# A change to a kernel

A Trainium2 kernel in raw Bass. Each change is traced through the code before it is run; then its result is given, and at the end why.

## The inputs

The reference program's inputs, by name, type and shape:

~~~text
x: float32 [128, 32, 128]
ctx_1024: float32 [128, 257, 128]
mask_BxSxS2_ik1: int32 [128, 32, 257]
L0_xattn_Wq: float32 [128, 128]
L0_xattn_bq: float32 [128]
L0_xattn_Wk: float32 [128, 128]
L0_xattn_bk: float32 [128]
L0_xattn_Wv: float32 [128, 128]
L0_xattn_bv: float32 [128]
L0_xattn_Wo: float32 [128, 128]
L0_xattn_bo: float32 [128]
L0_attn_w_q: float32 [128, 128]
L0_attn_w_k: float32 [128, 32]
L0_attn_w_v: float32 [128, 32]
L0_attn_w_o: float32 [128, 128]
L0_ffn_Wg: float32 [128, 8]
L0_ffn_W1: float32 [8, 128, 256]
L0_ffn_W2: float32 [8, 256, 128]
~~~

## The kernel

This version passes the check below. Parts that the changes do not touch are left out, as marked.

~~~python
from contextlib import ExitStack
import itertools
import numpy as np
import concourse.bass as bass
from concourse import mybir
F32 = mybir.dt.float32
I32 = mybir.dt.int32
F32R = mybir.dt.float32r
BF16 = mybir.dt.bfloat16
ALU = mybir.AluOpType
ACT = mybir.ActivationFunctionType
AX_X = mybir.AxisListType.X
P = 128
HD = 8
NG = 4
SQ = 32
# ... lines 17 to 19 left out
DENSE = 12
# ... lines 21 to 54 left out
def perceiver_block(nc, x, ctx_in, mask, Wq, bq, Wk, bk, Wv, bv, Wo, bo,
# ... lines 56 to 60 left out
    NT = T // P
# ... lines 62 to 70 left out
    LATE = DENSE // 4
    assert NT == DENSE + SORTED
    with ExitStack() as ctx:
        def sb(name, shape, dt=F32):
            return ctx.enter_context(nc.sbuf_tensor(name, shape, dt))
        def sem(name):
            return ctx.enter_context(nc.semaphore(name))
        banks01 = [ctx.enter_context(nc.psum_tensor(f"bank{i}", [P, 512], F32)) for i in range(2)]
        EB = ctx.enter_context(nc.psum_tensor("energy", [P, NG, 512], F32))
        banks67 = [ctx.enter_context(nc.psum_tensor(f"bank{i}", [P, 512], F32)) for i in (6, 7)]
        psum = [banks01[0][:, :], banks01[1][:, :]] + [EB[:, k, :] for k in range(NG)] \
# ... lines 82 to 98 left out
        qbias = sb("qbias", [P, 1])
        ones1 = sb("ones1", [1, P])
        sw_q = sb("sw_q", [P, P])
        sw_k = sb("sw_k", [P, NG * HD])
        sw_v = sb("sw_v", [P, NG * HD])
        sw_vg = sb("sw_vg", [P, NG, NG * HD])
        sw_o = sb("sw_o", [P, P])
        wqk = sb("wqk", [P, 4, P])
        wg_s = sb("wg_s", [P, E])
        X = sb("X", [P, NT, P])
        QT = sb("QT", [P, T])
        OT = sb("OT", [P, T])
        stats = sb("stats", [P, NT, 6])
        mv = sb("mv", [P, NT, 2])
        std = sb("std", [P, NT])
        rstd = sb("rstd", [P, NT])
        shift = sb("shift", [P, NT])
        mv2 = sb("mv2", [P, NT, 2])
        std2 = sb("std2", [P, NT])
        rstd2 = sb("rstd2", [P, NT])
        wlog = sb("wlog", [P, 2 * 8])
        STAT = sb("STAT", [P, NT, BT, 2, NG])
        ML = sb("ML", [P, NT], I32)
        MLB = sb("MLB", [P, NT])
        VL = sb("VL", [P, P])
        xn = sb("xn", [P, 2, 4, P])
        xg = sb("xg", [P, 2, 512])
        XV = sb("XV", [P, 4, 2, P])
        xt = XV[:, :, 0, :]
        KB = sb("KB", [P, 4, BT, NG, SQ])
        zero_row = sb("zero_row", [P, P])
        warm = sb("warm", [1, 1])
        thr = sb("thr", [P, 1], I32)
        sort_c = sb("sort_c", [P, 2 * P + 2 * SORTED + SLOTS + 45 + 8 * SORTED])
        fill = sb("fill", [P, ROW])
        before_s, ones_s = sort_c[:, 0:P], sort_c[:, P:2 * P]
        start_s, tile_s, token_s, digit_s, reset_s = (
            sort_c[:, 2 * P + a:2 * P + z] for a, z in itertools.pairwise(itertools.accumulate(
                (0, SORTED, SLOTS, SORTED, 45, 8 * SORTED))))
        cross = ExitStack()
        def sbc(name, shape, dt=F32):
            return cross.enter_context(nc.sbuf_tensor(name, shape, dt))
        KLT = sbc("KLT", [P, NB])
        KLB = sbc("KLB", [P, NB, 16])
        DIFF = sbc("DIFF", [P, 2, 4, NT, NG])
        MIN = sbc("MIN", [P, 4, NT, NG])
        TOTAL = sbc("TOTAL", [P, 4, NT, NG])
        COEF = sbc("COEF", [P, 2, NT, 4 * NG])
        VLT = sbc("VLT", [P, NT, P])
        OC = sbc("OC", [P, 2, BT * P])
        CX = sbc("CX", [P, 4, 2, KEYS // 32, 32])
        MK = sbc("MK", [P, 4, 2, KEYS], I32)
        MZ = sbc("MZ", [P, 4, 2, KEYS], BF16)
        CT = sbc("CT", [P, 2, 2 * KEYS])
        KS = sbc("KS", [P, 2, 2 * KEYS])
        VT = sbc("VT", [P, 4, 2 * KEYS])
        QB = sbc("QB", [P, 2, BT, 4, SQ])
        PR = sbc("PR", [P, BT, NG, KEYS])
        PT = sbc("PT", [P, 2, 2, NG, KEYS])
        cross.close()
        W1H = sb("W1H", [P, E, F], F32R)
        W1L = sb("W1L", [P, E, F], F32R)
        XH = sb("XH", [P, DENSE * P], F32R)
        XL = sb("XL", [P, DENSE * P], F32R)
        PAY = sb("PAY", [P, SORTED, ROW])
        QKR = sb("QKR", [P, 4, 2, P])
        QD = sb("QD", [P, 4, BT, 4, SQ])
        SP = sb("SP", [P, 4, BT, P])
        TQ = sb("TQ", [P, 4, 4, P])
        SX = sb("SX", [P, 4, 16, SQ])
        smx = sb("smx", [P, 4, 16])
        ssum = sb("ssum", [P, 4, 16])
        sinv = sb("sinv", [P, 4, 16])
        SO = sb("SO", [P, 4, P])
        w1_s = sb("w1_s", [P, E, F])
        w2_s = sb("w2_s", [P, E, FC, P])
        XSL = sb("XSL", [P, SLOTS - SORTED, ROW])
        GROUPS = [0, 2, 6, 13, SORTED, SLOTS]
        def row(t):
            return PAY[:, t, :] if t < SORTED else XSL[:, t - SORTED, :]
        def group_of(t):
            return sum(t >= g for g in GROUPS[1:])
        WAVES = [0, 8, 16, SLOTS]
        added = [0] * 16 + [E] * 16 + [12] * 8 + [16] * 8 + [20] * 8 + [24] * 8
        def kilobyte(k):
            return QT[:, k * F:(k + 1) * F] if k < 16 else OT[:, (k - 16) * F:(k - 15) * F] if k < 32 else \
                (KB, QD, SX, SP)[(k - 32) // 8][:, (k % 8) // 2][
                    (slice(None),) + ((slice(2 * (k % 2), 2 * (k % 2) + 2),) if k < 48 or k >= 56 else
                                      (slice(8 * (k % 2), 8 * (k % 2) + 8),))]
        def expert_w1(t):
            w = kilobyte(2 * t)
            return w if t < 16 else w.rearrange("p b g q -> p (b g q)") if t < 24 else w.rearrange("p n k -> p (n k)")
# ... lines 191 to 196 stand in the diff
        HST = xg[:, :, :].rearrange("p a c -> p (a c)")[:, 0:3 * F].rearrange("p (t f) -> p t f", t=3)
        CNT, CUM, FULL = (QKR[:, k, :, :].rearrange("p a t -> p (a t)")[:, 0:E * SORTED]
                          .rearrange("p (e i) -> p e i", e=E) for k in (0, 2, 3))
        TILES = sb("TILES", [P, 3, E])
        SLOTF = sb("SLOTF", [P, SORTED])
        SLOT = sb("SLOT", [P, SORTED], I32)
        PAST = sb("PAST", [1, SLOTS, E])
        OWNF = sb("OWNF", [1, SLOTS])
        OWN = sb("OWN", [1, SLOTS], I32)
        SPREAD = TQ
        RTO = xg
        OTP = SX
        ELAST = DIFF[:, 1, :, :, :]
        CLAST = xt[:, 0, :]
        CLT = xt[:, 1, :]
        v_last = nc.dram_tensor("v_last", (NB, P), F32, kind="Internal").ap()
        rows_in = nc.dram_tensor("rows_in", (SLOTS * P, ROW), F32, kind="Internal").ap()
        assert NB == P
        PRB = sb("PRB", [P, NT, E])
        rmx = sb("rmx", [P, NT])
        PRT = sb("PRT", [P, HALVES, P])
        assert HALVES == 2
        cmp_, GT, EQ, PFX = (QKR[:, k, :, :] for k in range(4))
        cnt = sb("cnt", [P, 3])
        trial = sb("trial", [P, 3], I32)
        trial_next = sb("trial_next", [P, 3], I32)
        digits = sb("digits", [P, 15, 3], I32)
        above = sb("above", [P, 3])
# ... lines 225 to 234 left out
        KEPT = [[OT[:, e * 512:(e + 1) * 512] for e in range(E)],
                [(KB if e < 4 else QD)[:, e % 4, :, :, :].rearrange("p b h q -> p (b h q)") for e in range(E)],
                [(SX if e < 4 else SP)[:, e % 4, :, :].rearrange("p b k -> p (b k)") for e in range(E)]]
# ... lines 238 to 320 left out
        a_s = sem("a_s")
        a_mx = sem("a_mx")
# ... lines 323 to 337 left out
        r_xn = sem("r_xn")
        r_tr = sem("r_tr")
        r_xt = sem("r_xt")
        r_xh = sem("r_xh")
# ... lines 342 to 359 left out
        f_keep = sem("f_keep")
# ... lines 361 to 382 left out
        def wait_reuse(eng, s, v):
            if not (isinstance(v, int) and v <= 0):
                eng.wait_ge(s, v)
# ... lines 386 to 397 left out
        def pipeline(eng, stages, n, width, lags):
            def step(t, j):
                for lag, body in stages:
                    if not isinstance(t, int) or 0 <= t - lag < n:
                        body(t - lag, (j - lag) % width)
            fill = width * ((lags + width - 1) // width + 1)
            for t in range(fill):
                step(t, t % width)
            if n // width - 1 > fill // width:
                with eng.Fori(fill // width, n // width - 1) as i:
                    for j in range(width):
                        step(i * width + j, j)
            for t in range(max(fill, n - width), n + lags):
                step(t, t % width)
# ... lines 412 to 421 left out
        N_S = 16 * (len(small_s) + 1 + NG)
        @block.sync
        def _(sp):
# ... lines 425 to 448 left out
            for g in range(NG):
                sp.dma_start(sw_o[g * 32:(g + 1) * 32, :],
                             w_o.rearrange("(k g d) c -> g k d c", k=NG, g=4)[g]).then_inc(ld_s, 16)
# ... lines 452 to 488 left out
            for g in range(LATE):
                sp.wait_ge(f_late, (g + 1) * (4 * E))
                store(g)
            sp.wait_ge(st_out, 16 * LATE)
            sp.wait_ge(st_row, 16 * SLOTS)
        @block.scalar
        def _(act):
            act.dma_start(CLAST, ctx_in[:, KC * P, :]).then_inc(ld_last, 16)
            for dst, src in small_q:
                act.dma_start(dst[:, :], src).then_inc(ld_q, 16)
            for j, bvec in enumerate((bq, bk, bv)):
                act.dma_start(bias[:, j:j + 1], bvec.rearrange("(c a) -> c a", a=1)).then_inc(ld_q, 16)
            act.dma_start(brow[:, :], bo.rearrange("(a c) -> a c", a=1)).then_inc(ld_q, 16)
            act.wait_ge(warm_ok, 1)
            GX = NT // NLX // 4
            def root(q):
                act.wait_ge(n0_std, q + 1)
                part = std[:, q * 4 * GX:(q + 1) * 4 * GX]
                nc.scalar.activation(part, part, ACT.Sqrt).then_inc(n0_rstd, 1)
            def evac_x(u, h):
                act.wait_ge(n0_tr, u + 1)
                wait_reuse(act, n0_q, u - 1)
                nc.scalar.activation(xg[:, h, :], psum[7 if h else 1], ACT.Copy).then_inc(n0_xt, 1)
            def evac_q(u, h):
                act.wait_ge(n0_q, u + 1)
                nc.scalar.activation(QT[:, bass.ds(u * 512, 512)], psum[2 + h][:, :], ACT.Identity,
                                     bias=qbias[:, :], scale=-SCALE).then_inc(n0_qt, 1)
            root(0)
            root(1)
            for u in range(NT // 4 - 1):
                if u == 2:
                    root(2)
                if u == 4:
                    root(3)
                    nc.scalar.activation(warm[:, :], warm[:, :], ACT.Exp)
                evac_x(u, u % 2)
                if u == 1:
                    act.wait_ge(n0_bias, 1)
                if u:
                    evac_q(u - 1, (u - 1) % 2)
            def evac_k(i, r):
                p, k, t = pair(i, r)
                act.wait_ge(pe_k, p + 1)
                wait_reuse(act, pe_s, p - 1)
                nc.scalar.activation(KS[:, k % 2, :], psum[0][:, :], ACT.Identity, bias=bias[:, 1:2])\
                    .then_inc(ev_k, 1)
            def evac_values(i, r):
                p, k, t = pair(i, r)
                act.wait_ge(pe_v, p + 1)
                wait_reuse(act, pe_o, 2 * p - 6)
                nc.scalar.activation(VT[:, k, :], psum[6], ACT.Copy).then_inc(ev_w, 1)
            def exponents(i, r, g):
                p, k, t = pair(i, r)
                act.wait_ge(dve_min, 4 * p + (g + 1))
                for e in range(2):
                    b = 2 * (k % 2) + e
                    nc.scalar.activation(PR[:, b, g, :], EB[:, g, e * KEYS:(e + 1) * KEYS], ACT.Exp,
                                         bias=STAT[:, bass.ds(t, 1), b, 1, g:g + 1].rearrange("p a g -> p (a g)"),
                                         scale=-1.0,
                                         accum_out=STAT[:, bass.ds(t, 1), b, 0, g:g + 1]
                                         .rearrange("p a g -> p (a g)")).then_inc(act_exp, 1)
            def step(i, r):
                p, k, t = pair(i, r)
                start = isinstance(p, int)
                if not (start and not 1 <= p < NP - 1):
                    evac_k(i, r + 1)
                if not (start and p < 1):
                    evac_values(i, r)
                for g in range(NG):
# ... lines 558 to 564 left out
            act.wait_ge(vl_ok, 1)
            act.dma_start(v_last, VL[:, :]).then_inc(st_vl, 16)
            step_range(act, step)
            act.wait_ge(m_diff, 4)
            nc.scalar.activation(DIFF[:, :, :, :, :], DIFF[:, :, :, :, :], ACT.Exp).then_inc(m_exp, 1)
            def spread(u, j):
                if u % 2 == 0:
                    act.wait_ge(m_coef, u + 1)
                wait_reuse(act, pe_ra, u - 1)
                nc.scalar.activation(SPREAD[:, j, :, :].rearrange("p i (h d) -> p (i h) d", d=HD),
                                     COEF[:, 0, 4 * u:4 * u + 4, :].rearrange("p i (h a) -> p (i h) a", a=1)
                                     .broadcast_to([P, 64, HD]), ACT.Copy).then_inc(act_spread, 1)
            def evac_inverse(u, j):
                act.wait_ge(pe_ra, u + 1)
                wait_reuse(act, pool_t1, u - 1)
                nc.scalar.activation(RTO[:, j, :], psum[6 + j][:, :], ACT.Copy).then_inc(act_r, 1)
            for u in range(NT // 4 + 1):
                if u == 4:
                    act.wait_ge(lg_tr, 1)
                    nc.scalar.activation(SO[:, 0, :], psum[4][:, 0:P], ACT.Copy).then_inc(lg_wo, 1)
                if u == 6:
                    act.wait_ge(lg_pe, 1)
                    nc.scalar.activation(wlog[:, :], psum[5][:, 0:2 * E], ACT.Copy).then_inc(lg_w, 1)
                if u < NT // 4:
                    spread(u, u % 2)
                if u:
                    evac_inverse(u - 1, (u - 1) % 2)
            act.wait_ge(ld_ffn, 32)
            nc.scalar.activation(W1H[:, :, :], w1_s[:, :, :], ACT.Copy).then_inc(w1_h, 1)
            act.wait_ge(n1_std, 1)
            nc.scalar.activation(std[:, :], std[:, :], ACT.Sqrt).then_inc(n1_rstd, 1)
            nc.scalar.activation(warm[:, :], warm[:, :], ACT.Exp)
            def centre(t, j):
                wait_reuse(act, a_tr, t - 3)
                nc.scalar.activation(xn[:, 0, j, :], X[:, bass.ds(t, 1), :].rearrange("p a c -> p (a c)"), ACT.Identity,
                                     bias=shift[:, bass.ds(t, 1)], scale=rstd[:, bass.ds(t, 1)]).then_inc(a_xn, 1)
            def evac_xv(t, j):
                if static(t) and t == 0:
                    act.wait_ge(a_tr, 1)
                else:
                    act.wait_ge(a_v, t)
                wait_reuse(act, a_o, t - 4)
                parts = slice(0, 1) if static(t) and t == 0 else slice(0, 2)
                nc.scalar.activation(XV[:, j, parts, :],
                                     psum[0][:, 0:2 * P].rearrange("p (a c) -> p a c", a=2)[:, parts, :], ACT.Copy)\
                    .then_inc(a_xt, 1)
            def evac_last_values(t, j):
                if static(t) and t == NT - 1:
                    act.wait_ge(a_v, NT)
                    act.wait_ge(a_o, NT - 4)
                    nc.scalar.activation(XV[:, NT % 4, 1, :], psum[0][:, P:2 * P], ACT.Copy).then_inc(a_xt, 1)
            def exp_scores(t, j):
                act.wait_ge(a_sx, t + 1)
                nc.scalar.activation(SX[:, j, :, :], SX[:, j, :, :], ACT.Exp, scale=SCALE).then_inc(a_ex, 1)
            def evac_probs(t, j):
                act.wait_ge(a_pt, t + 1)
                wait_reuse(act, a_o, t - 3)
                nc.scalar.activation(SP[:, j, :, :].rearrange("p b k -> p (b k)"), psum[6][:, :],
                                     ACT.Copy).then_inc(a_sp, 1)
            def evac_o(t, j):
                act.wait_ge(a_o, t + 1)
                wait_reuse(act, a_wo, t - 3)
# ... lines 627 to 644 stand in the diff
                for j in range(FC):
                    act.wait_ge(f_h, u * FC + (j + 1))
                    if j == 0 and not (isinstance(u, int) and u < 2):
                        act.wait_ge(f_y, u - 1)
                    nc.scalar.activation(HT[e % 2][j], psum[2 * (e % 2) + j][:, :], ACT.Gelu)\
                        .then_inc(f_g, 1)
            def keep(i, e):
                act.wait_ge(f_y, i * E + e + 1)
                nc.scalar.activation(KEPT[i][e], psum[4 + e % 2][:, :], ACT.Copy).then_inc(f_keep, 1)
            for u in range(LATE * E):
# ... lines 655 to 660 stand in the diff
                wait_reuse(act, s_h, t - 2)
                nc.scalar.activation(XST[:, t % 3, :], psum[6 + t % 2][:, 0:P], ACT.Copy).then_inc(s_xt, 1)
            def gelu_rows(t):
                act.wait_ge(s_h, t + 1)
                wait_reuse(act, s_y, t - 2)
                nc.scalar.activation(HST[:, t % 3, :], psum[t % 4][:, 0:F], ACT.Gelu).then_inc(s_g, 1)
            for t in range(SLOTS + 1):
                if t < SLOTS:
                    evac_rows(t)
                if t:
                    gelu_rows(t - 1)
        @block.gpsimd
        def _(pool):
            nc.gpsimd.memset(warm[:, :], 0.0).then_inc(warm_ok, 1)
            nc.gpsimd.memset(ones1[:, :], 1.0).then_inc(ones_ok, 1)
            nc.gpsimd.memset(zero_row[:, :], 0.0)
            nc.gpsimd.memset(fill[:, 0:ROW - 1], 0.0).then_inc(fill_ok, 1)
            nc.gpsimd.memset(fill[:, ROW - 1:ROW].bitcast(I32), NOWHERE).then_inc(fill_ok, 1)
            nc.gpsimd.memset(sw_vg[:, :, :], 0.0).then_inc(zero_ok, 1)
            def norm_queries(u, h):
                if u % 2 == 0:
                    pool.wait_ge(n0_inv, u // 2 + 1)
                wait_reuse(pool, n0_tr, u - 1)
                for j in (2, 3):
                    t = u * 4 + j
                    nc.gpsimd.tensor_scalar(xn[:, h, j, :], X[:, t, :], mv[:, t:t + 1, 0], rstd[:, t:t + 1],
                                            ALU.subtract, ALU.mult).then_inc(n0_xp, 1)
            def queries_by_head(t, k, first):
# ... lines 689 to 741 left out
            qv = sw_q[:, :].rearrange("p (k g a f) -> p k g a f", k=NG, g=4, a=2)
            kv = sw_k[:, :].rearrange("p (k g a f) -> p k g a f", k=NG, g=1, a=2)
            for a in range(2):
                for w, s in ((0, a), (1, 1 - a)):
                    nc.gpsimd.tensor_copy(
                        wqk[:, w, :].rearrange("p (g k a f) -> p k g a f", k=NG, g=4, a=2)[:, :, :, a, :],
                        qv[:, :, :, s, :]).then_inc(wqk_ok, 1)
                    nc.gpsimd.tensor_copy(
                        wqk[:, 2 + w, :].rearrange("p (g k a f) -> p k g a f", k=NG, g=4, a=2)[:, :, :, a, :],
                        kv[:, :, :, s, :].broadcast_to([P, NG, 4, 4])).then_inc(wqk_ok, 1)
            for g in range(NG):
# ... lines 753 to 765 left out
            def coefficients(c):
                cs = slice(8 * c, 8 * c + 8)
                pool.wait_ge(m_inv, c + 1)
                for w in range(2):
                    nc.gpsimd.tensor_tensor(COEF[:, w, cs, :].rearrange("p i (g k) -> p k i g", g=NG),
# ... lines 771 to 789 left out
                        coefficients(u // 2)
                    last_values(u, u % 2)
                if u:
                    weigh_out(u - 1, (u - 1) % 2)
            pool.wait_ge(w1_h, 1)
            nc.gpsimd.tensor_tensor(W1L[:, :, :], w1_s[:, :, :], W1H[:, :, :], ALU.subtract).then_inc(w1_l, 1)
            def rotate(t, j):
                pool.wait_ge(a_tq, 2 * t + 2)
                wait_reuse(pool, a_s, t - 3)
                nc.gpsimd.tensor_tensor(QKR[:, j, :, :], TQ[:, j, 0::2, :], TQ[:, j, 1::2, :], ALU.add)\
                    .then_inc(a_qk, 1)
            def spread_keys(t, j):
                pool.wait_ge(a_qk, t + 1)
                nc.gpsimd.tensor_tensor(
                    KB[:, j, :, :, :],
                    QKR[:, j, 1, :].rearrange("p (b a q) -> p b a q", b=BT, a=1).broadcast_to([P, BT, NG, SQ]),
                    headmask[:, :].rearrange("p (a h c) -> p a h c", a=1, c=1).broadcast_to([P, BT, NG, SQ]),
                    ALU.mult).then_inc(a_kb, 1)
            def normalise_probs(t, j):
                pool.wait_ge(a_inv, t + 1)
                nc.gpsimd.tensor_tensor(
                    SX[:, j, :, :], SX[:, j, :, :],
                    sinv[:, j, :].rearrange("p (n a) -> p n a", a=1).broadcast_to([P, 16, SQ]),
                    ALU.mult).then_inc(a_pn, 1)
            pipeline(pool, [(2, rotate), (4, normalise_probs), (2, spread_keys)], NT, 4, 6)
            def input_rest(u, h):
                pool.wait_ge(r_xh, u + 1)
                nc.gpsimd.tensor_tensor(XL[:, bass.ds(u * 512, 512)], xg[:, h, :],
                                        XH[:, bass.ds(u * 512, 512)], ALU.subtract).then_inc(r_xl, 1)
# ... lines 819 to 832 stand in the diff
            pool.wait_ge(ld_s, N_S)
            nc.gpsimd.tensor_copy(PAY[:, :, ROW - 1].bitcast(I32), token_s).then_inc(pay_x, 1)
            pool.wait_ge(pay_x, 2)
            pool.wait_ge(filled, 16)
            pool.wait_ge(r_pn, SORTED)
            pool.wait_ge(s_gate, 1)
            pool.wait_ge(s_slot, 1)
            for i in range(SORTED):
                nc.gpsimd.indirect_dma_start(rows_in[:, :], bass.IndirectOffsetOnAxis(SLOT[:, i:i + 1], 0),
                                             PAY[:, i, :], None).then_inc(sent, 16)
            for t in range(SLOTS):
                pool.wait_ge(ld_row[group_of(t)], 16)
                pool.wait_ge(s_f, t + 1)
                nc.gpsimd.indirect_dma_start(
                    out.rearrange("b s d -> (b s) d"),
                    bass.IndirectOffsetOnAxis(row(t)[:, ROW - 1:ROW].bitcast(I32), 0),
                    row(t)[:, P:2 * P], None, bounds_check=T - 1, oob_is_err=False).then_inc(st_row, 16)
        @block.tensor
        def _(pe):
            pe.wait_ge(ld_q, N_Q)
            pe.wait_ge(ld_last, 16)
            tr(psum[6][:, 0:P], CLAST).then_inc(pe_clt, 1)
            mm(psum[4][0:1, 0:P], bias[:, 2:3], wo_s[:, :]).then_inc(brow_pe, 1)
            pe.wait_ge(ones_ok, 1)
            pe.wait_ge(brow_ok, 1)
            mm(psum[5][:, 0:P], ones1[0:1, :], brow[0:1, :]).then_inc(brow_all, 1)
            def turn_norm(u, h):
                wait_reuse(pe, n0_xt, u - 1)
                for j in range(4):
                    pe.wait_ge(n0_xp if j >= 2 else n0_xn, 2 * u + (j % 2 + 1))
                    last = tr(psum[7 if h else 1][:, j * P:(j + 1) * P], xn[:, h, j, :])
                last.then_inc(n0_tr, 1)
            def queries(u, h):
# ... lines 866 to 882 left out
            def energies(i, r):
# ... lines 884 to 886 left out
                for g in range(NG):
                    rows = slice(32 * g, 32 * g + 32)
                    mm(EB[:, g, :], SEL_Q[rows, :], MZ[rows, k, :, :].rearrange("p e k -> p (e k)"), stop=False)
# ... lines 890 to 892 left out
                for e in range(2):
                    for g in range(NG):
                        rows = slice(32 * g, 32 * g + 32)
                        cols = slice(e * KEYS, (e + 1) * KEYS)
                        last = mm(EB[:, g, cols],
# ... lines 898 to 911 left out
            def attend(i, r):
# ... lines 913 to 916 left out
                for e in range(2):
                    b = 2 * (k % 2) + e
                    for j in range(KC):
                        for g in range(NG):
# ... lines 921 to 973 left out
            for k in range(4):
                for b in range(BT):
                    last = mm(psum[2 + k][32 * b:32 * b + 32, 0:NT * 2 * NG],
# ... lines 977 to 1018 left out
            pe.wait_ge(wqk_ok, 9 + NG)
            pe.wait_ge(ld_s, N_S)
            pe.wait_ge(dve_x1, NT // 4)
            def turn_x(t, j):
                pe.wait_ge(a_xn, t + 1)
                wait_reuse(pe, a_xt, t)
                tr(psum[0][:, 0:P], xn[:, 0, j, :]).then_inc(a_tr, 1)
# ... lines 1026 to 1032 left out
            def self_values(t, j):
                wait_reuse(pe, a_xt, t + 1)
                for b in range(BT):
                    for g in range(NG):
# ... lines 1037 to 1043 left out
            def scores(t, j):
                for b in range(BT):
                    for h in range(4):
                        rows = slice(32 * h, 32 * h + 32)
                        last = mm(EB[32 * b:32 * b + 32, h, 0:P],
                                  QKR[rows, j, 0, b * SQ:(b + 1) * SQ],
                                  KB[rows, j, b, :, :].rearrange("p g k -> p (g k)"))
                last.then_inc(a_s, 1)
            def turn_probs(t, j):
                pe.wait_ge(a_pn, t + 1)
                wait_reuse(pe, a_sp, t)
                for b in range(BT):
                    last = tr(psum[6][:, b * P:(b + 1) * P],
                              SX[:, j, 4 * b:4 * b + 4, :].rearrange("p n k -> p (n k)"))
                last.then_inc(a_pt, 1)
            def weigh_values(t, j):
                pe.wait_ge(a_sp, t + 1)
                pe.wait_ge(a_xt, t + 2)
                wait_reuse(pe, a_x2, t)
                for b in range(BT):
                    for g in range(4):
                        last = mm(psum[7][32 * g:32 * g + 32, b * SQ:(b + 1) * SQ],
                                  XV[:, (j + 1) % 4, 1, b * SQ:(b + 1) * SQ],
                                  SP[:, j, g, b * SQ:(b + 1) * SQ])
                last.then_inc(a_o, 1)
            def project_out(t, j):
                pe.wait_ge(a_so, t + 1)
                mm(psum[7][:, bass.ds(2 * P + t * E, E)], SO[:, j, :], wlog[:, 0:E])
                mm(psum[7][:, P:2 * P], SO[:, j, :], sw_o[:, :]).then_inc(a_wo, 1)
            pipeline(pe, [(3, await_scores), (6, project_out), (3, scores), (1, project), (0, turn_x), (5, weigh_values),
                          (1, self_values), (4, turn_probs)], NT, 4, 6)
# ... lines 1075 to 1080 stand in the diff
                    pe.wait_ge(r_xn, 4 * u + (j + 1))
                    last = tr(psum[4 + u % 2][:, j * P:(j + 1) * P], xn[:, u % 2, j, :])
                last.then_inc(r_tr, 1)
            def first_of_group(i):
                pe.wait_ge(r_xl, i + 1)
                if i == 0:
                    pe.wait_ge(ld_ffn, 32)
                    pe.wait_ge(w1_l, 1)
                    pe.wait_ge(r_lg, 1)
            def hidden(i, e, between):
                u = i * E + e
                if e == 0:
                    first_of_group(i)
                for j in range(FC):
                    if not (isinstance(u, int) and u < 2):
                        pe.wait_ge(f_g, (u - 2) * FC + (j + 1))
                    for k, (w_part, x_part) in enumerate(((W1H, XL), (W1L, XH), (W1H, XH))):
                        last = mm(psum[2 * (e % 2) + j][:, :], w_part[:, e, j * P:(j + 1) * P],
                                  x_part[:, bass.ds(i * 512, 512)], start=(k == 0), stop=(k == 2))
                    last.then_inc(f_h, 1)
                    between()
# ... lines 1102 to 1111 stand in the diff
                                  w2_s[:, e, j, :], start=(j == 0), stop=(j == FC - 1))
                    if t == 3:
                        last.then_inc(f_y, 1)
                    if t % 2:
                        between()
            nb = len(places)
            def router_step(k):
                pe.wait_ge(t_dve, k + 1)
                if k == 0:
                    for a in range(HALVES):
                        last = tr(psum[6][:, a * P:(a + 1) * P],
                                  PRB[:, a * 16:(a + 1) * 16, :].rearrange("p i e -> p (i e)"))
                elif k <= nb:
                    last = mm(psum[7][:, 0:3], same[:, :], cnt[:, :])
                elif k == nb + 1:
                    mm(psum[7][:, 0:1], same[:, :], cnt[:, 0:1])
                    for a in range(HALVES):
                        for c in range(a + 1):
                            last = mm(psum[7][:, 1 + a:2 + a], earlier[:, :] if c == a else same[:, :],
                                      tot[:, c:c + 1], start=(c == 0), stop=(c == a))
                elif k == nb + 2:
                    for a in range(HALVES):
                        last = tr(psum[6][:, a * P:(a + 1) * P], GT[:, a, :])
                else:
                    own = KEY[:, DENSE:NT, :].rearrange("p i e -> p (i e)")
                    mm(psum[7][:, 0:SORTED * E], ones_s, own)
                    last = mm(psum[7][:, SORTED * E:2 * SORTED * E], before_s, own)
                last.then_inc(t_pe, 1)
            steps = nb + 3
            passed = [0]
            def between():
                passed[0] += 1
                if passed[0] % 3 == 0 and passed[0] // 3 < steps:
                    router_step(passed[0] // 3)
            turn_dense(0)
            router_step(0)
# ... lines 1148 to 1160 stand in the diff
                pe.wait_ge(ld_row[group_of(t)], 16)
                if t < 2:
                    pe.wait_ge(s_slot, 1)
                wait_reuse(pe, s_xt, t - 1)
                tr(psum[6 + t % 2][:, 0:P], row(t)[:, 0:P]).then_inc(s_t, 1)
            def hidden_rows(t):
                pe.wait_ge(s_xt, t + 1)
                if t < 4:
                    pe.wait_ge(f_g, LATE * E * FC)
                wait_reuse(pe, s_g, t - 3)
                wave = wave_of(t)
                pe.wait_ge(ld_w[wave], 32 * (WAVES[wave + 1] - WAVES[wave]))
                for j in range(FC):
                    last = mm(psum[t % 4][:, j * P:(j + 1) * P],
                              expert_w1(t)[:, j * P:(j + 1) * P], XST[:, t % 3, :])
                last.then_inc(s_h, 1)
            def expand_rows(t):
                pe.wait_ge(s_g, t + 1)
                if t < 2:
                    pe.wait_ge(f_keep, LATE * E)
                wait_reuse(pe, s_f, t - 1)
                for j in range(FC):
                    last = mm(psum[4 + t % 2][:, 0:P], HST[:, t % 3, j * P:(j + 1) * P],
                              expert_w2(t)[:, j * P:(j + 1) * P],
                              start=(j == 0), stop=(j == FC - 1))
                last.then_inc(s_y, 1)
            for t in range(SLOTS + 2):
                if t < SLOTS:
# ... lines 1189 to 1194 left out
        def _(dve):
# ... lines 1196 to 1226 left out
            def norm_queries(u, h):
                wait_reuse(dve, n0_tr, u - 1)
                for j in (0, 1):
                    t = u * 4 + j
                    normalise(xn[:, h, j, :], X[:, t, :], t).then_inc(n0_xn, 1)
# ... lines 1232 to 1267 left out
            def key_minimum(i, r, g):
# ... lines 1269 to 1272 left out
                V.tensor_reduce(STAT[:, bass.ds(t, 1), b:b + 2, 1, g:g + 1].rearrange("p a b g -> p (a b g)"),
                                EB[:, g, :].rearrange("p (e k) -> p e k", e=2), AX_X, ALU.min).then_inc(dve_min, 1)
# ... lines 1275 to 1319 left out
            stat = EB[:, :, 0:NT * 2 * NG].rearrange("p k (i s g) -> p k i s g", i=NT, s=2)
            for k in range(4):
                V.tensor_tensor(ELAST[:, k, :, :],
                                psum[0].rearrange("p (i g k) -> p k i g", i=NT, g=NG)[:, k],
                                MLB[:, :].rearrange("p (i a) -> p i a", a=1).broadcast_to([P, NT, NG]),
# ... lines 1325 to 1353 left out
                                OTP[:, j, :, :].rearrange("p n k -> p (n k)"), psum[j], ALU.add).then_inc(dve_otn, 1)
            def cross_residual(u, j):
                dve.wait_ge(pe_x1, u + 1)
                xi = X[:, 4 * u:4 * u + 4, :].rearrange("p i c -> p (i c)")
                V.tensor_tensor(xi, xi, psum[2 + j], ALU.add).then_inc(dve_x1, 1)
            def cross_statistics(u):
                dve.wait_ge(dve_x1, u + 1)
                for t in range(4 * u, 4 * u + 4):
                    V.bn_stats(stats[:, t, :], X[:, t, :]).then_inc(dve_st1, 1)
            invert(0)
            invert(1)
            for u in range(NT // 4 + 1):
                if u < NT // 4:
                    add_last(u, u % 2)
                if u in (0, 1):
                    invert(2 + u)
                if u:
                    cross_residual(u - 1, (u - 1) % 2)
                    cross_statistics(u - 1)
            dve.wait_ge(dve_st1, 2 * NT)
            moments(n1_std)
            inverse_root(n1_rstd, n1_shift)
            def rotary(t, j):
                dve.wait_ge(a_p, t + 1)
                wait_reuse(dve, a_qk, t - 3)
                for w in range(2):
                    V.tensor_tensor(
                        TQ[:, j, w::2, :].rearrange("p w (b s) -> p w b s", b=BT),
# ... lines 1382 to 1395 stand in the diff
                dve.wait_ge(a_ex, t + 1)
                V.tensor_reduce(ssum[:, j, :], SX[:, j, :, :], AX_X, ALU.add).then_inc(a_sum, 1)
            def invert_sums(t, j):
                dve.wait_ge(a_sum, t + 1)
                V.reciprocal(sinv[:, j, :], ssum[:, j, :]).then_inc(a_inv, 1)
            def residual(t, j):
                dve.wait_ge(a_wo, t + 1)
                xi = X[:, bass.ds(t, 1), :].rearrange("p a c -> p (a c)")
                V.tensor_tensor(xi, xi, psum[7][:, P:2 * P], ALU.add).then_inc(a_x2, 1)
            def statistics(t, j):
# ... lines 1406 to 1413 stand in the diff
                return v.rearrange("p (i a) -> p i a", a=1).broadcast_to([P, NT, E])
            own, added = (psum[k][:, 2 * P:2 * P + NT * E].rearrange("p (i e) -> p i e", e=E) for k in (0, 7))
            dve.wait_ge(a_wo, NT)
            link(V.tensor_tensor(rmx[:, :], mv[:, :, 0], mv2[:, :, 0], ALU.subtract))
            link(V.tensor_tensor(PRB[:, :, :], own, over_experts(std[:, :]), ALU.mult))
            V.tensor_tensor(PRB[:, :, :], PRB[:, :, :], added, ALU.add).then_inc(r_lg, 1)
            dve.wait_ge(r_lg, 1)
            link(V.tensor_tensor(KEY[:, :, :], over_experts(rmx[:, :]),
                                 wlog[:, E:2 * E].rearrange("p (a e) -> p a e", a=1).broadcast_to([P, NT, E]), ALU.mult))
            link(V.tensor_tensor(PRB[:, :, :], PRB[:, :, :], KEY[:, :, :], ALU.add))
            dve.wait_ge(n2_rstd, 1)
            V.reciprocal(rstd2[:, :], std2[:, :]).then_inc(r_inv, 1)
            dve.wait_ge(r_inv, 1)
            link(V.tensor_tensor(PRB[:, :, :], PRB[:, :, :], over_experts(rstd2[:, :]), ALU.mult))
            link(V.tensor_reduce(rmx[:, :], PRB[:, :, :], AX_X, ALU.max))
            V.tensor_tensor(PRB[:, :, :], PRB[:, :, :], over_experts(rmx[:, :]), ALU.subtract).then_inc(t_act, 1)
            dve.wait_ge(t_exp, 1)
            link(V.tensor_reduce(rmx[:, :], PRB[:, :, :], AX_X, ALU.add))
            link(V.reciprocal(any_[:, :], rmx[:, :]))
            V.tensor_tensor(PRB[:, :, :], PRB[:, :, :], over_experts(any_[:, :]), ALU.mult).then_inc(t_dve, 1)
            dve.wait_ge(t_pe, 1)
            link(V.tensor_copy(PRT[:, :, :].rearrange("p a t -> p (a t)"), psum[6][:, 0:HALVES * P]))
            prt = PRT[:, :, :].rearrange("p a t -> p (a t)")
            cmpf = cmp_[:, :, :].rearrange("p a t -> p (a t)")
            nb = len(places)
            dve.wait_ge(wqk_ok, 9 + NG)
            for r, place in enumerate(places):
                now = digits[:, 0, :] if r == 0 else trial[:, :]
# ... lines 1442 to 1475 left out
            def choose(a, z):
# ... lines 1477 to 1484 left out
                link(V.tensor_reduce(any_[:, part], key, AX_X, ALU.max))
                link(V.tensor_scalar(rmx[:, part], any_[:, part], 0.0, None, ALU.is_lt))
                link(V.copy_predicated(key, over(rmx).bitcast(I32), prb))
                link(V.tensor_reduce(any_[:, part], key, AX_X, ALU.max))
                link(V.tensor_tensor(key, key, over(any_), ALU.is_equal))
                link(V.tensor_tensor(key, key, by_rank, ALU.mult))
                link(V.tensor_reduce(rmx[:, part], key, AX_X, ALU.max))
# ... lines 1492 to 1503 left out
            V.tensor_reduce(PAY[:, :, 2 * P], GATE[:, DENSE:NT, :], AX_X, ALU.max).then_inc(s_gate, 1)
# ... lines 1505 to 1516 left out
            link(V.tensor_reduce(needed, FULL[:, :, :], AX_X, ALU.add))
# ... lines 1518 to 1523 left out
            link(V.tensor_reduce(SLOTF[:, :], CUM[:, :, :].rearrange("p e i -> p i e"), AX_X, ALU.add))
# ... lines 1525 to 1527 left out
            link(V.tensor_reduce(OWNF[:, :], PAST[:, :, :], AX_X, ALU.add))
# ... lines 1529 to 1532 left out
            def add_kept(i, e):
                dve.wait_ge(f_keep, i * E + e + 1)
# ... lines 1535 to 1541 left out
            for i in range(LATE):
# ... lines 1543 to 1568 left out
~~~

## The check

Each version is built for the chip and then run in the instruction-level simulator with its race detector on. The run must end, and the outputs must be finite and agree with the reference within bounds. A version can fail by a data race, a semaphore race, a deadlock, NaN or inf, wrong values, a read of memory that it has not written, or a refusal by the build. The simulator fills memory that was never written with NaN and refuses most reads of bytes that still belong to an earlier tile.

## Change 1, to the kernel above

~~~diff
--- before.py
+++ after.py
@@ -191,6 +191,7 @@
         def expert_w2(t):
             w = kilobyte(2 * t + 1)
             return w if t < 16 else w.rearrange("p b g q -> p (b g q)") if t < 24 else w.rearrange("p n k -> p (n k)")
+        TURNED = {2: 1, 7: 2}
         def wave_of(t):
             return sum(t >= w for w in WAVES[1:])
         XST = xn[:, 0, 0:3, :]
@@ -627,18 +628,19 @@
                 nc.scalar.activation(SO[:, j, :], psum[7][:, 0:P], ACT.Copy).then_inc(a_so, 1)
             act.wait_ge(n1_shift, 1)
             centre(0, 0)
-            pipeline(act, [(5, evac_probs), (0, evac_xv), (1, evac_last_values), (3, exp_scores), (5, evac_o),
-                           (-1, centre)], NT, 4, 6)
+            pipeline(act, [(1, evac_xv), (5, evac_probs), (-1, centre), (3, exp_scores), (5, evac_o),
+                           (1, evac_last_values)], NT, 4, 6)
             act.wait_ge(n2_std, 1)
             nc.scalar.activation(std2[:, :], std2[:, :], ACT.Sqrt).then_inc(n2_rstd, 1)
             nc.scalar.activation(warm[:, :], warm[:, :], ACT.Exp)
             act.wait_ge(t_act, 1)
             nc.scalar.activation(PRB[:, :, :], PRB[:, :, :], ACT.Exp).then_inc(t_exp, 1)
-            for u in range(LATE):
+            def evac_dense(u):
                 act.wait_ge(r_tr, u + 1)
                 wait_reuse(act, r_xl, u - 1)
                 nc.scalar.activation(xg[:, u % 2, :], psum[4 + u % 2], ACT.Copy).then_inc(r_xt, 1)
                 nc.scalar.activation(XH[:, u * 512:(u + 1) * 512], psum[4 + u % 2], ACT.Copy).then_inc(r_xh, 1)
+            evac_dense(0)
             nc.scalar.activation(warm[:, :], warm[:, :], ACT.Gelu)
             def gelu(i, e):
                 u = i * E + e
@@ -655,6 +657,8 @@
                 gelu(u // E, u % E)
                 if u:
                     keep((u - 1) // E, (u - 1) % E)
+                if u in TURNED:
+                    evac_dense(TURNED[u])
             keep(LATE - 1, E - 1)
             def evac_rows(t):
                 act.wait_ge(s_t, t + 1)
@@ -819,14 +823,15 @@
             def normalised(dst, t):
                 return nc.gpsimd.tensor_scalar(dst, X[:, t, :], mv2[:, t:t + 1, 0], rstd2[:, t:t + 1],
                                                ALU.subtract, ALU.mult)
+            def norm_dense(u):
+                wait_reuse(pool, r_tr, u - 1)
+                for j in range(4):
+                    normalised(xn[:, u % 2, j, :], 4 * u + j).then_inc(r_xn, 1)
             pool.wait_ge(r_inv, 1)
-            for u in range(LATE + 1):
-                if u < LATE:
-                    wait_reuse(pool, r_tr, u - 1)
-                    for j in range(4):
-                        normalised(xn[:, u % 2, j, :], 4 * u + j).then_inc(r_xn, 1)
-                if u:
-                    input_rest(u - 1, (u - 1) % 2)
+            norm_dense(0)
+            input_rest(0, 0)
+            norm_dense(1)
+            norm_dense(2)
             for t in range(DENSE, NT):
                 normalised(PAY[:, t - DENSE, 0:P], t).then_inc(r_pn, 1)
             nc.gpsimd.tensor_copy(PAY[:, :, P:2 * P], X[:, DENSE:NT, :]).then_inc(pay_x, 1)
@@ -1075,6 +1080,8 @@
             def turn_dense(u):
                 if u == 0:
                     pe.wait_ge(a_sx, NT)
+                else:
+                    pe.wait_ge(f_keep, {1: 2, 2: 7}[u])
                 wait_reuse(pe, r_xt, u - 1)
                 wait_reuse(pe, r_xh, u - 1)
                 for j in range(4):
@@ -1102,10 +1109,12 @@
             def expand(i, e, between):
                 u = i * E + e
                 pe.wait_ge(f_g, u * FC + FC)
-                if u < 2:
-                    pe.wait_ge(r_xh, LATE)
-                else:
+                if u == 0:
+                    pe.wait_ge(r_xh, 1)
+                if u >= 2:
                     pe.wait_ge(f_keep, u - 1)
+                if u - 1 in TURNED:
+                    pe.wait_ge(r_xh, TURNED[u - 1] + 1)
                 for t in range(4):
                     for j in range(FC):
                         last = mm(psum[4 + e % 2][:, t * P:(t + 1) * P], HT[e % 2][j][:, t * P:(t + 1) * P],
@@ -1148,13 +1157,11 @@
             for u in range(LATE * E):
                 if u % E == 0:
                     hidden(u // E, 0, between)
-                if u == 0:
-                    turn_dense(1)
                 if u % E + 1 < E:
                     hidden(u // E, u % E + 1, between)
-                if u == 0:
-                    turn_dense(2)
                 expand(u // E, u % E, between)
+                if u in TURNED:
+                    turn_dense(TURNED[u])
                 if u == 14:
                     router_step(steps)
             def turn_rows(t):
@@ -1382,14 +1389,15 @@
                         psum[1][:, :].rearrange("p (w b s) -> p w b s", w=4, b=BT)[:, w::2],
                         rope[:, w, :].rearrange("p (c d s) -> p c d s", c=1, d=1)
                         .broadcast_to([P, 2, BT, SQ]), ALU.mult).then_inc(a_tq, 1)
+            def energy():
+                return EB[:, :, 0:P].rearrange("p h (g k) -> p h g k", g=NG)
+            def maxima(t, j):
+                dve.wait_ge(a_s, t + 1)
+                V.tensor_reduce(smx[:, j, :].rearrange("p (h g) -> p h g", h=4), energy(), AX_X, ALU.max).then_inc(a_mx, 1)
             def shift_scores(t, j):
-                dve.wait_ge(a_s, t + 1)
-                energy = EB[:, :, 0:P].rearrange("p h (g k) -> p h g k", g=NG)
-                V.tensor_reduce(smx[:, j, :].rearrange("p (h g) -> p h g", h=4), energy, AX_X,
-                                ALU.max).then_inc(a_mx, 1)
                 wait_reuse(dve, a_pt, t - 3)
                 dve.wait_ge(a_mx, t + 1)
-                V.tensor_tensor(SX[:, j, :, :].rearrange("p (h g) k -> p h g k", h=4), energy,
+                V.tensor_tensor(SX[:, j, :, :].rearrange("p (h g) k -> p h g k", h=4), energy(),
                                 smx[:, j, :].rearrange("p (h g a) -> p h g a", h=4, a=1).broadcast_to([P, 4, NG, SQ]),
                                 ALU.subtract).then_inc(a_sx, 1)
             def sum_probs(t, j):
@@ -1406,8 +1414,8 @@
                 dve.wait_ge(a_x2, t + 1)
                 V.bn_stats(stats[:, bass.ds(t, 1), :].rearrange("p a s -> p (a s)"),
                            X[:, bass.ds(t, 1), :].rearrange("p a c -> p (a c)")).then_inc(a_st, 1)
-            pipeline(dve, [(4, sum_probs), (4, invert_sums), (6, residual), (3, shift_scores), (6, statistics),
-                           (1, rotary)], NT, 4, 6)
+            pipeline(dve, [(4, sum_probs), (6, residual), (4, invert_sums), (3, maxima), (6, statistics),
+                           (3, shift_scores), (1, rotary)], NT, 4, 6)
             dve.wait_ge(a_st, NT)
             moments(n2_std, mv=mv2, std=std2)
             def over_experts(v):
~~~

### Trace

1. The hunks, in order.
- New dictionary `TURNED = {2: 1, 7: 2}`, no memory.
- ACT pipeline: `evac_xv` goes from lag 0 to 1 and stages are reordered (psum[0], XV, SP, SX, xn; a_xt, a_sp, a_xn, a_ex, a_so). The loop over LATE becomes `evac_dense(u)` (psum[4 + u % 2], xg, XH; r_tr, r_xl, r_xt, r_xh), called once before the gelus.
- ACT gelu loop: `evac_dense(TURNED[u])` at u = 2 and 7.
- Pool: the loop of norms and `input_rest` becomes `norm_dense(0)`, `input_rest(0, 0)`, `norm_dense(1)`, `norm_dense(2)` (xn, XL; r_xn, r_xl).
- PE `turn_dense`: new wait on f_keep, 2 for u = 1 and 7 for u = 2.
- PE `expand`: waits on r_xh are redistributed.
- PE main loop: `turn_dense(1)` and `(2)` move behind expands 2 and 7.
- DVE: `shift_scores` splits into `maxima` and `shift_scores` (smx, EB, SX; a_mx, a_sx).
- DVE pipeline: stages are reordered.

2. Pipeline bounds. DENSE is 12, so LATE is 3. `PRB[:, a * 16:(a + 1) * 16, :]` with HALVES = 2 gives NT = 32. For lags 6 and width 4, `fill` is 4 * (9 // 4 + 1) = 12, the Fori covers steps 12 to 27, and the tail 28 to 37. At lag 1, evac_xv(0) runs at static step 1 and evac_xv(31) at static step 32, so the special case `t == 0` is still static. Centre(1) runs at step 0 in slot (0 + 1) % 4 = 1. The indices hold.

3. Can `evac_xv` at lag 1 block the PE? At PE step s the printed stages are await_scores(s-3), project_out(s-6), scores(s-3), project(s-1), turn_x(s), weigh_values(s-5), self_values(s-1), turn_probs(s-4). That evacuation waits a_v ≥ s-1, from self_values(s-2) in PE step s-1, and a_o ≥ s-5, from weigh_values(s-6), also in PE step s-1. weigh_values(s-6) needs evac_probs(s-6) from ACT step s-1. Every edge goes back a step or forward within one. At s = 16: evac_xv(15) waits a_v 15 and a_o 11, both from PE step 15. No cycle.

4. Are the bytes safe? evac_xv(t) writes values t-1 over values t-5; a_o ≥ t-4 counts weigh_values(0..t-5). At the end, evac_xv(31) and evac_last_values(31) share step 32, with evac_probs(27) between. The last waits are a_v 32 and a_o 28. self_values(31) needs a_xt 32, already issued. weigh_values(27) needs a_sp 28, issued earlier in that step, and a_x2 27, from residual(26). It overwrites XV[:, 0, 1], the values of tile 27, which a_o 28 covers. In this pipeline `turn_x` and `self_values` rewrite psum[0] only after `wait_reuse(pe, a_xt, ...)`. Closed.

5. DVE order. At step s: sum_probs(s-4) needs exp_scores(s-4) of ACT step s-1; residual(s-6) needs project_out(s-6), which needs evac_o(s-6) of ACT step s-1; invert_sums(s-4) follows its sum through a_sum; maxima(s-3) waits a_s; shift_scores(s-3) waits a_mx of its own tile, which stands in for the removed a_s wait because maxima waits for a_s. sinv(t) is rewritten after shift_scores(t) waited a_pt ≥ t-3, hence after normalise_probs(t-4). PE weigh_values(s-5) waits a_x2 for residual(s-6), whose producer is earlier in the same PE step. The body of `await_scores` is left out; nothing printed forms a cycle.

6. Dense phase, first trips. `turn_dense(0)` writes psum[4]; evac_dense(0) makes r_xt = 1, r_xh = 1. input_rest(0) waits r_xh 1, writes XL[:, 0:512] and makes r_xl = 1. hidden(0, 0) enters `first_of_group(0)`, which waits r_xl ≥ 1. expand(0, 0) overwrites psum[4] after r_xh 1. expand(0, 1) takes psum[5], last read as energies; `pe.wait_ge(a_sx, NT)` in turn_dense(0) covers that. Closed.

7. Does the move of turn_dense(1) deadlock or collide? It sits behind expand(0, 2) and writes psum[5], last read by keep(0, 1), the second f_keep; it waits f_keep 2. ACT at u = 2 runs gelu(2), keep(0, 1), then evac_dense(1) on r_tr 2, so keep comes first. Pool: norm_dense(1) writes xn[:, 1], norm_dense(2) waits r_tr ≥ 1 and writes xn[:, 0], so r_xn reaches 12. expand(0, 3) reuses psum[5] after r_xh ≥ 2. At u = 7, turn_dense(2) uses psum[4], kept as the seventh f_keep, and waits for 7. evac_dense(2) waits r_xl ≥ 1, given by input_rest(0), so xg[:, 0] is free. expand(1, 0) waits r_xh ≥ 3. The banks are safe.

8. Who computes XL for groups 1 and 2? The removed Pool loop, `for u in range(LATE + 1)` with `if u: input_rest(u - 1, (u - 1) % 2)`, issued input_rest(0), (1) and (2), giving r_xl = 3. The new text issues only `input_rest(0, 0)`. Is another call further on? After norm_dense(2) the Pool normalises PAY, copies X to PAY, waits for ld_s, fills the token column, waits, and issues the indirect DMAs to the end of the block. That whole stretch is printed, between the hunk and `pool.wait_ge(ld_s, N_S)` onward. The left-out Pool lines all precede the definition of `input_rest`. No other hunk adds an increment of r_xl. So r_xl stops at 1.

9. Who waits for more? `first_of_group(i)` does `pe.wait_ge(r_xl, i + 1)`. At u = 8, `u % E == 0` calls hidden(1, 0, between), which enters first_of_group(1) and waits r_xl ≥ 2. The PE stops there on every schedule. ACT, having done keep(0, 7)'s predecessors, meets gelu(1, 0), that is u = 8, and waits f_h ≥ 17, which needs those matmuls; it stops too. The DVE's add_kept waits f_keep, SP waits `f_late`, and none of these can raise r_xl. The Pool's remaining work has no path to it. XL[:, 512:1536], which would be unwritten, is never read, since the wait precedes the matmul.

10. Could something surface earlier? Up to u = 7 the checks of steps 3 to 7 found ordered accesses and monotone semaphores. No new operand is of an unusual kind: the splits reuse the same instructions on the same engines, and `energy()` returns the same view. No allocation grows.

11. Ranking. The only fault found is the lost pair input_rest(1) and input_rest(2). It is certain on every schedule: PE waits for r_xl 2 with r_xl final at 1, and the run cannot end. Forecast: a hang in the dense expert phase, at the first matmul of group 1.

Verdict before the run: it deadlocks (chance of passing: 3 in 100).

### Result

The version failed with a data race.

~~~text
RaceCondition: Single-core race (core 0)
READ(warm) without proper synchronization with prior op WRITE(warm) which is Activation instruction #856, but this READ is only synchronized with Activation instructions through #855.
Prior Instruction I-1996 : ACT Activation out=[dt.float32@warm_set:[[1, 1], [1, 1]]] in=[dt.float32@warm_set:[[1, 1], [1, 1]], 0, 1, 0] func=ActivationFunctionType.Exp 
Current Instruction I-2002 : ACT Activation out=[dt.float32@warm_set:[[1, 1], [1, 1]]] in=[dt.float32@warm_set:[[1, 1], [1, 1]], 0, 1, 0] func=ActivationFunctionType.Gelu 
~~~

## Trying a fix

The message says that the Gelu read of `warm` is synchronized with Activation only through #855, while the Exp write is #856. Issue order makes #855 the `std2` Sqrt, whose `n2_rstd` ACT learns of through `t_act`. Formerly `evac_dense(1)`'s equivalent waited for `r_tr` 2; `turn_dense(1)` followed `router_step(0)`, hence `t_dve` and `t_exp`, raised by the PRB Exp behind #856. The change leaves only `evac_dense(0)` before Gelu, and `r_tr` 1 precedes `router_step(0)`. ACT must see `t_exp` 1 before Gelu; waiting there leaves the turns where the change put them. Steps 8 and 9 also hold: `r_xl` stops at 1. `input_rest(1, 1)` and `input_rest(2, 0)` belong after all dense norms and the PAY work, yet before the Pool's wait for `s_gate`, which likely needs later router steps.

~~~diff
--- before.py
+++ after.py
@@ -642,4 +642,5 @@
                 nc.scalar.activation(XH[:, u * 512:(u + 1) * 512], psum[4 + u % 2], ACT.Copy).then_inc(r_xh, 1)
             evac_dense(0)
+            act.wait_ge(t_exp, 1)
             nc.scalar.activation(warm[:, :], warm[:, :], ACT.Gelu)
             def gelu(i, e):
@@ -836,4 +837,6 @@
                 normalised(PAY[:, t - DENSE, 0:P], t).then_inc(r_pn, 1)
             nc.gpsimd.tensor_copy(PAY[:, :, P:2 * P], X[:, DENSE:NT, :]).then_inc(pay_x, 1)
+            input_rest(1, 1)
+            input_rest(2, 0)
             pool.wait_ge(ld_s, N_S)
             nc.gpsimd.tensor_copy(PAY[:, :, ROW - 1].bitcast(I32), token_s).then_inc(pay_x, 1)
~~~

The wait for `t_exp` covers the warm Exp and cannot block, since its producer is already issued. The two rests bring `r_xl` to 3: `r_xh` 2 and 3 come at ACT steps 2 and 7, before PE asks for `r_xl` 2 and 3. No memory is added. The remaining risk is another ordering that the old early turns supplied, particularly in left-out DVE or SP lines; the printed buffers have direct waits, so passing is likely. Chance of passing: 82 in 100.

The patched version passed the check.

The run confirms the patch as a whole, though not on a chip; no run had the `t_exp` wait or the two rests alone. It cures both faults, and it adds order. Gelu can no longer start before the PRB Exp completes, and the Pool's token copy now follows both rests. They could stand after that copy instead. The try's "ACT must see `t_exp` 1" is also too strict: a wait for `r_xl` 1 before Gelu would order the pair as well, through `r_xh` 1; that was not run. That `s_gate` needs later router steps was a guess at left-out lines.

## Why change 1 failed

The checker's rule is that issue order on ACT does not cover a read after a write, as its message shows for this pair; a wait or an explicit drain must. Before the change, `r_xl` 1 at u = 2 and `r_tr` 3 also supplied such a wait, through `r_xh` 1 and `r_xt` 1.

On a chip a stale read would touch only a dead value: the printed code uses `warm` only in its memset and these activations. Likely only the checker objects; not run.

The trace in hindsight. Step 10 said "Up to u = 7 the checks of steps 3 to 7 found ordered accesses", but no step visited `warm`. Step 6 went from evac_dense(0) on to input_rest(0) and the matmuls, past `nc.scalar.activation(warm[:, :], warm[:, :], ACT.Gelu)`, which the second hunk shows as context. Listing the waits lost with the old loop between Exp and Gelu would have exposed it: `r_tr` 2 and 3, and `r_xl` 1 at u = 2.

Step 11's "The only fault found" was therefore incomplete. Its ranking failed because the Gelu precedes gelu(0, 0), well before u = 8.

Steps 8 and 9 hold. The hang they found was not run, because the race ended the run first. The patched version adds `input_rest(1, 1)` and `input_rest(2, 0)`, and its run ended.

To carry over. When a loop is cut short or moved past a later instruction, list the waits it loses and check whether they, taken together, held every round trip through another engine that ordered two same-engine accesses, scratch tiles such as `warm` included. In the old loop any one of the lost waits was enough to order the pair. After finding a certain hang, still check every access issued before it.
